# Four-layer graph neural network over a batch of 128-node graphs

A Trainium2 kernel in Tile, and a series of changes to it. Each change is traced through the code, then its result is given.

The kernel sends 128 graphs through two attention layers, a gated recurrent layer and a relational layer, four graphs to a group. Each group runs as three Python generators, `head`, `body` and `tail`; the letters of `PERIOD` interleave their steps so that the work of several groups overlaps. TensorE multiplies into eight PSUM banks, four under the tag `ps` and four under `gate`, while VectorE, ScalarE and GpSimd work on SBUF tiles that share slots by tag. Some transposes run on TensorE; others load rows from DRAM, either an input or a DRAM tile that they were stored to, as 32×32 squares and transpose each square on VectorE. Tile orders all accesses, and a final block under `tc.If(redo > 0)` repeats the batch with four relations if any adjacency value is above 1.

## The inputs

The reference program's inputs, by name, type and shape:

~~~text
x: float32 [128, 128, 256]
adj: int32 [128, 128, 128]
L0_gnn_W: float32 [256, 256]
L0_gnn_a_src: float32 [4, 64]
L0_gnn_a_dst: float32 [4, 64]
L1_gnn_weight: float32 [3, 256, 256]
L1_gnn_w_ih: float32 [768, 256]
L1_gnn_w_hh: float32 [768, 256]
L1_gnn_b_ih: float32 [768]
L1_gnn_b_hh: float32 [768]
L2_gnn_adj: float32 [1]
L2_gnn_weight: float32 [4, 256, 256]
L2_gnn_bias: float32 [256]
L3_gnn_W: float32 [256, 256]
L3_gnn_a: float32 [1, 512]
~~~

## The kernel

This version passes the check below.

~~~python
from contextlib import ExitStack
import concourse.bass as bass
import concourse.tile as tile
from concourse import mybir
from concourse.bass import ts
from concourse.masks import make_identity
from concourse._compat import with_exitstack
F32 = mybir.dt.float32
BF16 = mybir.dt.bfloat16
I32 = mybir.dt.int32
AF = mybir.ActivationFunctionType
ALU = mybir.AluOpType
AX = mybir.AxisListType
P = 128
N = 128
D = 256
C = D // P
H, F = 4, 64
L = 3
R = 4
Q = 32
G = 4
EPS = 1e-5
SLOPE = 0.2
NEG = -1e30
@with_exitstack
def kernel_body(ctx: ExitStack, tc: tile.TileContext, a: dict, out: bass.AP):
    nc = tc.nc
    x, adj = a["x"], a["adj"]
    B = x.shape[0]
    NG = B // G
    cp = ctx.enter_context(tc.tile_pool(name="const", bufs=1))
    sp = ctx.enter_context(tc.tile_pool(name="work", bufs=1))
    dp = ctx.enter_context(tc.tile_pool(name="scratch", bufs=2, space=bass.MemoryType.DRAM))
    pp = ctx.enter_context(tc.tile_pool(name="psum", bufs=4, space=bass.MemoryType.PSUM))
    def bank(*shape, tag="ps"):
        t = pp.tile([P, 512], F32, tag=tag, name=tag)
        n = 1
        for s in shape:
            n *= s
        if len(shape) == 1:
            return t[:, :n]
        names = "abcd"[: len(shape)]
        sizes = {k: s for k, s in zip(names[1:], shape[1:])}
        return t[:, :n].rearrange(f"p ({' '.join(names)}) -> p {' '.join(names)}", **sizes)
    def matmul(ps, lhsT, rhs, start=True, stop=True):
        nc.tensor.matmul(ps, lhsT, rhs, start=start, stop=stop)
    def transpose(ps, src):
        nc.tensor.transpose(ps, src, ident)
    ident = cp.tile([P, P], F32, tag="ident", name="ident")
    make_identity(nc, ident)
    neghalf = cp.tile([P, G], F32, tag="neghalf", name="neghalf")
    nc.gpsimd.memset(neghalf, -0.5)
    negone = cp.tile([P, 1], F32, tag="negone", name="negone")
    nc.gpsimd.memset(negone, -1.0)
    unmet = cp.tile([P, NG], F32, tag="unmet", name="unmet")
    def squares(t, src):
        for b in range(P // Q):
            nc.sync.dma_start(
                t[ts(b, Q)].rearrange("r (i s) -> r i s", s=Q),
                src.rearrange("(i r) m -> r i m", r=Q)[:, :, ts(b, Q)],
            )
    def turned_squares(src, name):
        rows = src.shape[1] * P
        d = dp.tile([rows, P], F32, tag="turn", name=f"d_{name}", bufs=4)
        nc.sync.dma_start(d.rearrange("(k p) m -> p k m", p=P), src)
        t = sp.tile([P, rows], F32, tag="sq", name=f"sq_{name}", bufs=2)
        squares(t, d)
        return t
    def load_adj(g, graphs):
        at = sp.tile([P, G, N], I32, tag="adj", name=f"adj_{g}", bufs=4)
        nc.sync.dma_start(at, adj[graphs].rearrange("g n m -> n g m"))
        return at
    def load_rows(g, graphs):
        xt = sp.tile([P, G, D], F32, tag="x0", name=f"x0_{g}")
        nc.sync.dma_start(xt, x[graphs].rearrange("g n d -> n g d"))
        return xt
    def load_x_squares(g, graphs):
        t = sp.tile([P, C, G * N], F32, tag="x0s", name=f"x0s_{g}")
        for c in range(C):
            squares(t[:, c, :], x[graphs].rearrange("g n d -> (g n) d")[:, ts(c, P)])
        return t
    def load_adj_squares(g, graphs):
        t = sp.tile([P, G * N], I32, tag="adj_s", name=f"adj_s_{g}")
        squares(t, adj[graphs].rearrange("g n m -> (g n) m"))
        return t
    queued = {0: (load_adj(0, slice(0, G)), load_x_squares(0, slice(0, G)))}
    w0 = cp.tile([P, C, D + 2 * H], F32, tag="w0", name="w0")
    nc.sync.dma_start(w0[:, :, :D], a["L0_gnn_W"].rearrange("(c p) o -> p c o", p=P))
    vec = sp.tile([P, 4, D], F32, tag="y", name="vec", bufs=2)
    nc.sync.dma_start(vec[:, 0, :], a["L0_gnn_a_src"].rearrange("h f -> (h f)").partition_broadcast(P))
    nc.sync.dma_start(vec[:, 1, :], a["L0_gnn_a_dst"].rearrange("h f -> (h f)").partition_broadcast(P))
    nc.sync.dma_start(vec[:, 2, :], a["L3_gnn_a"][0, :D].partition_broadcast(P))
    nc.sync.dma_start(vec[:, 3, :], a["L3_gnn_a"][0, D:].partition_broadcast(P))
    w1 = []
    for l, tag in enumerate(("hr", "xb", "x3T")):
        w1.append(sp.tile([P, C, D], F32, tag=tag, name=f"w1_{l}"))
        nc.scalar.dma_start(w1[l], a["L1_gnn_weight"][l].rearrange("(c p) o -> p c o", p=P))
    wih = []
    for e, tag in enumerate(("wh3", "x3")):
        wih.append(sp.tile([P, 3 * D], F32, tag=tag, name=f"wih_{e}"))
        nc.scalar.dma_start(wih[e], a["L1_gnn_w_ih"][e * P : (e + 1) * P, :])
    whh = cp.tile([P, C, 3 * D], F32, tag="whh", name="whh")
    nc.scalar.dma_start(whh, a["L1_gnn_w_hh"].rearrange("(c p) o -> p c o", p=P))
    bih = cp.tile([P, 3 * C], F32, tag="bih", name="bih")
    nc.scalar.dma_start(bih, a["L1_gnn_b_ih"])
    bhh = cp.tile([P, 3 * C], F32, tag="bhh", name="bhh")
    nc.scalar.dma_start(bhh, a["L1_gnn_b_hh"])
    w2 = cp.tile([P, C, D], F32, tag="w2", name="w2")
    def load_w2(t, r):
        nc.scalar.dma_start(t, a["L2_gnn_weight"][r].rearrange("(c p) o -> p c o", p=P))
        return t
    load_w2(w2, 0)
    b2 = cp.tile([P, D], F32, tag="b2", name="b2")
    nc.scalar.dma_start(b2, a["L2_gnn_bias"].partition_broadcast(P))
    w3 = cp.tile([P, C, D + 2], F32, tag="w3", name="w3")
    nc.scalar.dma_start(w3[:, :, :D], a["L3_gnn_W"].rearrange("(c p) o -> p c o", p=P))
    for c in range(C):
        for i in range(4):
            w, nh = (w0, H) if i < 2 else (w3, 1)
            prod = sp.tile([P, D], F32, tag="n", name=f"prod_{c}_{i}", bufs=2)
            nc.vector.tensor_mul(prod, w[:, c, :D], vec[:, i, :])
            lo = D + i % 2 * nh
            nc.vector.tensor_reduce(w[:, c, lo : lo + nh], prod.rearrange("p (h f) -> p h f", h=nh), AX.X, ALU.add)
    identb = cp.tile([P, P], BF16, tag="identb", name="identb")
    nc.vector.tensor_copy(identb, ident)
    picks = {}
    for S in (G * H, G):
        one = sp.tile([3 * S, S], F32, tag="pick", name=f"one_{S}", bufs=2)
        nc.vector.tensor_add(one, ident[: 3 * S, :S], ident[: 3 * S, S : 2 * S])
        nc.vector.tensor_add(one, one, ident[: 3 * S, 2 * S : 3 * S])
        picks[S] = cp.tile([3 * S, S, P], BF16, tag=f"pick{S}", name=f"pick_{S}")
        nc.vector.tensor_copy(picks[S], one.unsqueeze(2).to_broadcast([3 * S, S, P]))
    bhalf = cp.tile([P, 2 * C], F32, tag="bhalf", name="bhalf")
    nc.vector.tensor_add(bhalf, bih[:, : 2 * C], bhh[:, : 2 * C])
    nc.vector.tensor_scalar(bhalf, bhalf, 0.5, None, ALU.mult)
    bhn = cp.tile([P, C], F32, tag="bhn", name="bhn")
    nc.vector.tensor_scalar(bhn, bhh[:, 2 * C :], 0.5, None, ALU.mult)
    wc = cp.tile([P, L, C, 3 * D], F32, tag="wc", name="wc")
    def fold_weights():
        for l in range(L):
            w1T = sp.tile([P, C, D], F32, tag="agT", name=f"w1T_{l}", bufs=4)
            for e in range(C):
                ps = bank(C, P)
                for c in range(C):
                    transpose(ps[:, c, :], w1[l][:, c, ts(e, P)])
                nc.scalar.copy(w1T[:, e, :].rearrange("p (c d) -> p c d", c=C), ps)
            for c in range(C):
                for lo, hi in ((0, 512), (512, 3 * D)):
                    ps = bank(hi - lo)
                    for e in range(C):
                        matmul(ps, w1T[:, e, ts(c, P)], wih[e][:, lo:hi], start=e == 0, stop=e == C - 1)
                    nc.vector.tensor_copy(wc[:, l, c, lo:hi], ps)
    def transposed(src, tag, name, bufs=1):
        t = sp.tile([P, C, G * N], F32, tag=tag, name=name, bufs=bufs)
        for c in range(C):
            ps = bank(G, N)
            for g in range(G):
                transpose(ps[:, g, :], src[:, g, ts(c, P)])
            nc.scalar.copy(t[:, c, :].rearrange("p (g n) -> p g n", g=G), ps)
        return t
    def layernorm(y, tag, name, bufs=1):
        st = sp.tile([P, G, 6], F32, tag="st", name=f"st_{name}", bufs=2)
        mv = sp.tile([P, G, 2], F32, tag="mv", name=f"mv_{name}", bufs=2)
        rs = sp.tile([P, G], F32, tag="rs", name=f"rs_{name}", bufs=2)
        mr = sp.tile([P, G], F32, tag="mr", name=f"mr_{name}", bufs=2)
        o = sp.tile([P, G, D], F32, tag=tag, name=name, bufs=bufs)
        for g in range(G):
            nc.vector.bn_stats(st[:, g, :], y[:, g, :])
        for g in range(G):
            nc.vector.bn_aggr(mv[:, g, :], st[:, g, :])
        nc.vector.tensor_scalar(rs, mv[:, :, 1], EPS, None, ALU.add)
        nc.gpsimd.tensor_tensor(rs, rs, neghalf, ALU.pow)
        nc.vector.scalar_tensor_tensor(mr, mv[:, :, 0], -1.0, rs, ALU.mult, ALU.mult)
        for g in range(G):
            nc.scalar.activation(
                o[:, g, :], y[:, g, :], AF.Identity, bias=mr[:, g : g + 1], scale=rs[:, g : g + 1]
            )
        return o
    def residual_elu(h, xin, name):
        for k in range(0, G, 2):
            s = slice(k, k + 2)
            t = sp.tile([P, 2, D], F32, tag="elu", name=f"elu_{name}_{k}", bufs=3)
            nc.vector.tensor_scalar(t, h[:, s], 0.0, None, ALU.min)
            nc.scalar.activation(t, t, AF.Exp)
            nc.vector.scalar_tensor_tensor(t, h[:, s], 0.0, t, ALU.max, ALU.add)
            nc.vector.scalar_tensor_tensor(h[:, s], t, -1.0, xin[:, s], ALU.add, ALU.add)
        return h
    def softmax_unscaled(em, nm, den, cols):
        nc.vector.scalar_tensor_tensor(em, em, SLOPE, em, ALU.mult, ALU.max)
        nc.vector.tensor_reduce(nm[:, cols], em, AX.X, ALU.max, negate=True)
        for r, i in enumerate(range(cols.start, cols.stop)):
            nc.scalar.activation(
                em[:, r, :], em[:, r, :], AF.Exp, bias=nm[:, i : i + 1], accum_out=den[:, i : i + 1]
            )
    def split(cols, name):
        g, h = cols.shape[1], cols.shape[2]
        t = sp.tile([P, 3, g, h], BF16, tag="split", name=f"split_{name}", bufs=2)
        r = sp.tile([P, g, h], F32, tag="rest", name=f"rest_{name}", bufs=2)
        nc.vector.tensor_copy(t[:, 0], cols)
        nc.vector.tensor_sub(r, cols, t[:, 0])
        nc.vector.tensor_copy(t[:, 1], r)
        nc.vector.tensor_sub(t[:, 2], r, t[:, 1])
        return t.rearrange("p k g h -> p (k g h)")
    def as_rows(cols, name):
        k = cols.shape[1]
        ps = pp.tile([P, 1024], BF16, tag="ps", name="psb")[:k, :N]
        nc.tensor.transpose(ps, cols, identb)
        rows = sp.tile([k, N], BF16, tag="rows", name=f"rows_{name}", bufs=2)
        nc.scalar.copy(rows, ps)
        return rows
    def absent(adj_t, name):
        nbias = sp.tile([P, G, N], F32, tag="nbias", name=f"nbias_{name}", bufs=2)
        nc.vector.tensor_scalar(nbias, adj_t, 0.0, NEG, ALU.is_le, ALU.mult)
        return nbias
    def head(st, inputs):
        g0, graphs = st["g"], st["graphs"]
        adj_t, x0s = inputs()
        st["adj"] = adj_t
        xT = sp.tile([P, C, G * N], F32, tag="x0T", name=f"x0T_{g0}")
        nc.vector.transpose(xT.rearrange("p c m -> p (c m)"), x0s.rearrange("p c m -> p (c m)"))
        if st["relations"] < R:
            above = sp.tile([P, G, N], F32, tag="adj_T", name=f"above_{g0}")
            nc.scalar.activation(above, adj_t, AF.Relu, bias=negone, accum_out=unmet[:, g0 : g0 + 1])
        nbias = absent(adj_t, f"0_{g0}")
        wh = sp.tile([P, G, D + 2 * H], F32, tag="wh0", name=f"wh0_{g0}")
        for g in range(G):
            ps = bank(D + 2 * H)
            for c in range(C):
                matmul(ps, xT[:, c, ts(g, N)], w0[:, c, :], start=c == 0, stop=c == C - 1)
            nc.scalar.copy(wh[:, g, :], ps)
        parts = split(wh[:, :, D + H :], f"0_{g0}")
        yield
        rows = as_rows(parts, f"0_{g0}")
        nm = sp.tile([P, G * H], F32, tag="nm", name=f"nm0_{g0}", bufs=2)
        den = sp.tile([P, G * H], F32, tag="den", name=f"den0_{g0}", bufs=2)
        ems = []
        for k in range(0, G, 2):
            em = sp.tile([P, 2, H, N], F32, tag="em", name=f"em0_{g0}_{k}", bufs=2)
            for g in range(k, k + 2):
                ps = bank(H, N)
                for h in range(H):
                    matmul(ps[:, h, :], picks[G * H][:, g * H + h, :], rows)
                for h in range(H):
                    nc.vector.scalar_tensor_tensor(
                        em[:, g - k, h, :], ps[:, h, :], wh[:, g, D + h : D + h + 1], nbias[:, g, :], ALU.add, ALU.add
                    )
                softmax_unscaled(em[:, g - k], nm, den, slice(g * H, (g + 1) * H))
            ems.append(turned_squares(em.rearrange("p g h n -> p (g h) n"), f"em0_{g0}_{k}"))
        x0 = load_rows(g0, graphs)
        yield
        y = sp.tile([P, G, D], F32, tag="y", name=f"y0_{g0}", bufs=2)
        for k in range(0, G, 2):
            aT = sp.tile([P, 2, H, N], F32, tag="aT", name=f"aT0_{g0}_{k}", bufs=2)
            nc.vector.transpose(aT.rearrange("p g h n -> p (g h n)"), ems[k // 2])
            cols = slice(k * H, (k + 2) * H)
            nc.vector.reciprocal(den[:, cols], den[:, cols])
            ps = bank(2, H, F)
            for i in range(2):
                for h in range(H):
                    matmul(ps[:, i, h, :], aT[:, i, h, :], wh[:, k + i, ts(h, F)])
            nc.vector.tensor_tensor(
                y[:, k : k + 2, :].rearrange("p g (h f) -> p (g h) f", h=H),
                ps.rearrange("p g h f -> p (g h) f"),
                den[:, cols].unsqueeze(2).to_broadcast([P, 2 * H, F]),
                ALU.mult,
            )
            if k + 2 < G:
                yield
        residual_elu(y, x0, f"0_{g0}")
        st["x1"] = layernorm(y, "x1", f"x1_{g0}", bufs=2)
        edge = sp.tile([P, G, N], F32, tag="edge", name=f"edge_{g0}", bufs=2)
        nc.vector.tensor_scalar(edge, adj_t, 0.0, None, ALU.not_equal)
        st["edge"] = edge
        yield
    def neighbours(src, edge, c, name):
        agT = sp.tile([P, G * N], F32, tag="agT", name=name, bufs=4)
        ps = bank(G, N)
        for g in range(G):
            matmul(ps[:, g, :], src[:, g, :], edge[:, g, :])
        nc.vector.tensor_copy(agT, ps.rearrange("p g n -> p (g n)"))
        return agT
    def body(st):
        g0, x1, edge = st["g"], st["x1"], st["edge"]
        hT = transposed(x1, "hT", f"h0T_{g0}", bufs=3)
        agT = [neighbours(x1[:, :, ts(c, P)], edge, c, f"agT0{c}_{g0}") for c in range(C)]
        for l in range(L):
            last = l == L - 1
            hn = sp.tile([P, C, G * N], F32, tag="hT", name=f"h{l + 1}T_{g0}", bufs=3)
            ag_next = []
            def turn(c, hn=hn, ag_next=ag_next, l=l):
                ps = bank(G, N)
                for g in range(G):
                    transpose(ps[:, g, :], hn[:, c, ts(g, N)])
                hN = sp.tile([P, G, N], F32, tag="hN", name=f"h{l + 1}N{c}_{g0}", bufs=2)
                nc.scalar.copy(hN, ps)
                ag_next.append(neighbours(hN, edge, c, f"agT{l + 1}{c}_{g0}"))
            for c in range(C):
                parts = (
                    (0, (whh, wc[:, l])),
                    (1, (whh, wc[:, l])),
                    (2, (whh,)),
                    (2, (wc[:, l],)),
                )
                gates = [bank(G * N, tag="gate") for _ in parts]
                order = [(k, w) for k in range(C) for w in (whh, wc[:, l])]
                cuts = (order[:2], order[2:3], order[3:]) if c == 0 else (order,)
                for some in cuts:
                    for ps, (sel, ws) in zip(gates, parts):
                        for k, w in some:
                            if (w is whh and ws[0] is whh) or (w is not whh and ws[-1] is not whh):
                                first = k == 0 and (w is whh) == (ws[0] is whh)
                                final = k == C - 1 and (w is whh) == (ws[-1] is whh)
                                s = hT[:, k, :] if w is whh else agT[k]
                                matmul(ps, w[:, k, ts(sel * C + c, P)], s, start=first, stop=final)
                    if some is cuts[0] and c == 0 and l > 0:
                        yield
                        turn_last(1)
                rz = sp.tile([P, 2, G * N], F32, tag="rz", name=f"rz{l}{c}_{g0}", bufs=2)
                for sel in range(2):
                    b = bhalf[:, sel * C + c : sel * C + c + 1]
                    nc.scalar.activation(rz[:, sel, :], gates[sel], AF.Tanh, bias=b, scale=0.5)
                n = sp.tile([P, G * N], F32, tag="n", name=f"n{l}{c}_{g0}", bufs=2)
                nc.scalar.activation(n, gates[2], AF.Identity, bias=bhn[:, c : c + 1], scale=0.5)
                nc.vector.scalar_tensor_tensor(n, rz[:, 0, :], 1.0, n, ALU.add, ALU.mult)
                nc.vector.tensor_add(n, n, gates[3])
                nc.scalar.activation(n, n, AF.Tanh, bias=bih[:, 2 * C + c : 2 * C + c + 1])
                d = sp.tile([P, G * N], F32, tag="d", name=f"d{l}{c}_{g0}", bufs=2)
                nc.gpsimd.tensor_sub(d, hT[:, c, :], n)
                nc.vector.scalar_tensor_tensor(d, rz[:, 1, :], 1.0, d, ALU.add, ALU.mult)
                nc.vector.scalar_tensor_tensor(hn[:, c, :], d, 0.5, n, ALU.mult, ALU.add)
                if c == 0:
                    yield
            if not last:
                turn(0)
            turn_last = turn
            hT, agT = hn, ag_next
        st["h"] = hT
        yield
    def tail(st):
        g0, x1, hT, adj_t, relations = st["g"], st["x1"], st["h"], st["adj"], st["relations"]
        adj_s = load_adj_squares(g0, st["graphs"])
        y = sp.tile([P, G, D], F32, tag="y", name=f"y1_{g0}", bufs=2)
        for c in range(C):
            ps = bank(G, N)
            for g in range(G):
                transpose(ps[:, g, :], hT[:, c, ts(g, N)])
            nc.vector.tensor_add(y[:, :, ts(c, P)], ps, x1[:, :, ts(c, P)])
        x2 = layernorm(y, "x2", f"x2_{g0}")
        xb = sp.tile([P, G, D], F32, tag="xb", name=f"xb_{g0}")
        for g in range(G):
            nc.gpsimd.tensor_add(xb[:, g, :], x2[:, g, :], b2)
        yield
        adj_T = sp.tile([P, G, N], I32, tag="adj_T", name=f"adj_T_{g0}")
        nc.vector.transpose(adj_T.rearrange("p g n -> p (g n)"), adj_s)
        y = sp.tile([P, G, D], F32, tag="y", name=f"y2_{g0}", bufs=2)
        step = G // relations
        for k in range(0, G, step):
            rel = sp.tile([P, step, relations, N], F32, tag="rel", name=f"rel_{g0}_{k}")
            for r in range(relations):
                nc.vector.tensor_scalar(rel[:, :, r, :], adj_T[:, k : k + step, :], float(r + 1), None, ALU.is_equal)
            hr = sp.tile([P, C, step, relations, N], F32, tag="hr", name=f"hr_{g0}_{k}")
            for c in range(C):
                ps = bank(step, relations, N)
                for g in range(k, k + step):
                    matmul(ps[:, g - k], x2[:, g, ts(c, P)], rel[:, g - k])
                nc.scalar.copy(hr[:, c], ps)
            if k + step == G:
                yield
            for pair in range(k, k + step, 2):
                graphs = range(pair, min(pair + 2, k + step))
                ps = bank(len(graphs), D)
                for i in graphs:
                    for r in range(relations):
                        w = w2 if r == 0 else load_w2(sp.tile([P, C, D], F32, tag="w2r", name=f"w2r_{r}_{i}"), r)
                        for c in range(C):
                            matmul(
                                ps[:, i - pair, :],
                                hr[:, c, i - k, r, :],
                                w[:, c, :],
                                start=r == 0 and c == 0,
                                stop=r == relations - 1 and c == C - 1,
                            )
                s = slice(graphs.start, graphs.stop)
                nc.vector.tensor_add(y[:, s, :], ps, xb[:, s, :])
        x3 = layernorm(y, "x3", f"x3_{g0}")
        nbias = absent(adj_t, f"3_{g0}")
        yield
        xT = transposed(x3, "x3T", f"x3T_{g0}")
        wh = sp.tile([P, G, D + 2], F32, tag="wh3", name=f"wh3_{g0}")
        for g in range(G):
            ps = bank(D + 2)
            for c in range(C):
                matmul(ps, xT[:, c, ts(g, N)], w3[:, c, :], start=c == 0, stop=c == C - 1)
            nc.scalar.copy(wh[:, g, :], ps)
        parts = split(wh[:, :, D + 1 :], f"3_{g0}")
        yield
        rows = as_rows(parts, f"3_{g0}")
        em = sp.tile([P, G, N], F32, tag="em3", name=f"em3_{g0}")
        nm = sp.tile([P, G], F32, tag="nm", name=f"nm3_{g0}", bufs=2)
        den = sp.tile([P, G], F32, tag="den", name=f"den3_{g0}", bufs=2)
        ps = bank(G, N)
        for g in range(G):
            matmul(ps[:, g, :], picks[G][:, g, :], rows)
        for g in range(G):
            nc.vector.scalar_tensor_tensor(
                em[:, g, :], ps[:, g, :], wh[:, g, D : D + 1], nbias[:, g, :], ALU.add, ALU.add
            )
        softmax_unscaled(em, nm, den, slice(0, G))
        nc.vector.reciprocal(den, den)
        yield
        aT = sp.tile([P, G, N], F32, tag="aT3", name=f"aT3_{g0}")
        ps = bank(G, N)
        for g in range(G):
            transpose(ps[:, g, :], em[:, g, :])
        nc.scalar.copy(aT, ps)
        yield
        y = sp.tile([P, G, D], F32, tag="y", name=f"y3_{g0}", bufs=2)
        for k in range(0, G, 2):
            ps = bank(2, D)
            for g in range(k, k + 2):
                matmul(ps[:, g - k, :], aT[:, g, :], wh[:, g, :D])
            nc.vector.tensor_tensor(
                y[:, k : k + 2, :], ps, den[:, k : k + 2].unsqueeze(2).to_broadcast([P, 2, D]), ALU.mult
            )
        residual_elu(y, x3, f"3_{g0}")
        o = layernorm(y, "o", f"o_{g0}")
        st["store"](o)
        yield
    PERIOD = "btebabtabteebhbth"
    def start(g0):
        st = {"g": g0, "graphs": slice(g0 * G, (g0 + 1) * G), "relations": 1}
        def inputs():
            got = queued.pop(g0)
            if g0 + 1 < NG:
                graphs = slice((g0 + 1) * G, (g0 + 2) * G)
                queued[g0 + 1] = (load_adj(g0 + 1, graphs), load_x_squares(g0 + 1, graphs))
            return got
        def store(o):
            nc.sync.dma_start(out[st["graphs"]].rearrange("g n d -> n g d"), o)
        st["store"] = store
        return st, head(st, inputs)
    def step(gen):
        if gen is not None:
            next(gen, None)
    states, heads = {}, {}
    states[0], heads[0] = start(0)
    step(heads[0])
    step(heads[0])
    fold_weights()
    for _ in heads.pop(0):
        pass
    states[1], heads[1] = start(1)
    step(heads[1])
    step(heads[1])
    t = None
    for p in range(NG + 2):
        b = body(states[p]) if p < NG else None
        e, t = t, tail(states.pop(p - 1)) if 0 < p <= NG else None
        if p + 2 < NG:
            states[p + 2], heads[p + 2] = start(p + 2)
        turns = {"b": b, "h": heads.get(p + 2), "a": heads.pop(p + 1, None), "t": t, "e": e}
        for which in PERIOD:
            step(turns[which])
    total = sp.tile([P, 1], F32, tag="total", name="total")
    nc.vector.tensor_reduce(total, unmet, AX.X, ALU.add)
    ones = sp.tile([P, 1], F32, tag="ones", name="ones")
    nc.vector.memset(ones, 1.0)
    ps = bank(1)
    matmul(ps[:1, :], total, ones)
    again = sp.tile([1, 1], I32, tag="again", name="again")
    nc.vector.tensor_scalar(again, ps[:1, :], 0.0, None, ALU.is_gt)
    redo = nc.values_load(again[:1, :1], min_val=0, max_val=1)
    with tc.If(redo > 0):
        with tc.For_i(0, B, G) as first:
            graphs = bass.ds(first, G)
            def inputs():
                return load_adj("all", graphs), load_x_squares("all", graphs)
            def store(o):
                nc.sync.dma_start(out[graphs].rearrange("g n d -> n g d"), o)
            st = {"g": "all", "graphs": graphs, "relations": R, "store": store}
            for stage in (lambda: head(st, inputs), lambda: body(st), lambda: tail(st)):
                for _ in stage():
                    pass
_INS = [
    "x", "adj", "L0_gnn_W", "L0_gnn_a_src", "L0_gnn_a_dst", "L1_gnn_weight", "L1_gnn_w_ih", "L1_gnn_w_hh",
    "L1_gnn_b_ih", "L1_gnn_b_hh", "L2_gnn_weight", "L2_gnn_bias", "L3_gnn_W", "L3_gnn_a",
]
_OUT = ((128, 128, 256), "float32")
def kernel(**inputs):
    import numpy as _np
    import concourse.bacc as _bacc
    import concourse.tile as _tile
    from concourse import mybir as _mybir
    from concourse.bass_utils import run_bass_kernel_spmd as _run
    laid = {name: _np.asarray(inputs[name]) for name in _INS}
    for name in ("L1_gnn_w_ih", "L1_gnn_w_hh", "L3_gnn_W"):
        laid[name] = laid[name].T
    for name in ("L1_gnn_b_ih", "L1_gnn_b_hh"):
        laid[name] = laid[name].reshape(-1, P).T
    nc = _bacc.Bacc("TRN2", target_bir_lowering=False, num_devices=1)
    arrays, args = {}, {}
    for name in _INS:
        v = _np.ascontiguousarray(laid[name])
        arrays[f"in_{name}_dram"] = v
        args[name] = nc.dram_tensor(
            f"in_{name}_dram", v.shape, _mybir.dt.from_np(v.dtype), kind="ExternalInput"
        ).ap()
    shape, dtype = _OUT
    out = nc.dram_tensor("out_0_dram", shape, _mybir.dt.from_np(_np.dtype(dtype)), kind="ExternalOutput").ap()
    with _tile.TileContext(nc) as tc:
        kernel_body(tc, args, out)
    r = _run(nc, [arrays], core_ids=[0])
    return r.results[0]["out_0_dram"]
~~~

## The check

Each version is built for the chip and then run in the instruction-level simulator with its race detector on. The run must end, and the outputs must be finite and agree with the reference within bounds. A version can fail by a data race (a PSUM bank conflict among them), a semaphore race, a deadlock, NaN or inf, wrong values, a read of memory that it has not written, or a refusal by the build. The simulator fills memory that was never written with NaN and refuses most reads of bytes that still belong to an earlier tile. Tile gives a tile its slot at its first write; tiles of one tag take their slots in the order in which the code first writes them, while other ready work may be reordered; a deadlock over slots is found when the kernel is built.

## Change 1, to the kernel above

~~~diff
--- before.py
+++ after.py
@@ -60,11 +60,15 @@
                 t[ts(b, Q)].rearrange("r (i s) -> r i s", s=Q),
                 src.rearrange("(i r) m -> r i m", r=Q)[:, :, ts(b, Q)],
             )
-    def turned_squares(src, name):
-        rows = src.shape[1] * P
+    def turned_squares(name, *parts):
+        rows = sum(part.shape[1] for part in parts) * P
         d = dp.tile([rows, P], F32, tag="turn", name=f"d_{name}", bufs=4)
-        nc.sync.dma_start(d.rearrange("(k p) m -> p k m", p=P), src)
-        t = sp.tile([P, rows], F32, tag="sq", name=f"sq_{name}", bufs=2)
+        lo = 0
+        for part in parts:
+            hi = lo + part.shape[1] * P
+            nc.sync.dma_start(d[lo:hi].rearrange("(k p) m -> p k m", p=P), part)
+            lo = hi
+        t = sp.tile([P, rows], F32, tag="sq", name=f"sq_{name}", bufs=4)
         squares(t, d)
         return t
     def load_adj(g, graphs):
@@ -151,13 +155,9 @@
                     for e in range(C):
                         matmul(ps, w1T[:, e, ts(c, P)], wih[e][:, lo:hi], start=e == 0, stop=e == C - 1)
                     nc.vector.tensor_copy(wc[:, l, c, lo:hi], ps)
-    def transposed(src, tag, name, bufs=1):
+    def transposed(squares, tag, name, bufs=1):
         t = sp.tile([P, C, G * N], F32, tag=tag, name=name, bufs=bufs)
-        for c in range(C):
-            ps = bank(G, N)
-            for g in range(G):
-                transpose(ps[:, g, :], src[:, g, ts(c, P)])
-            nc.scalar.copy(t[:, c, :].rearrange("p (g n) -> p g n", g=G), ps)
+        nc.vector.transpose(t.rearrange("p c m -> p (c m)"), squares)
         return t
     def layernorm(y, tag, name, bufs=1):
         st = sp.tile([P, G, 6], F32, tag="st", name=f"st_{name}", bufs=2)
@@ -217,8 +217,7 @@
         g0, graphs = st["g"], st["graphs"]
         adj_t, x0s = inputs()
         st["adj"] = adj_t
-        xT = sp.tile([P, C, G * N], F32, tag="x0T", name=f"x0T_{g0}")
-        nc.vector.transpose(xT.rearrange("p c m -> p (c m)"), x0s.rearrange("p c m -> p (c m)"))
+        xT = transposed(x0s.rearrange("p c m -> p (c m)"), "x0T", f"x0T_{g0}")
         if st["relations"] < R:
             above = sp.tile([P, G, N], F32, tag="adj_T", name=f"above_{g0}")
             nc.scalar.activation(above, adj_t, AF.Relu, bias=negone, accum_out=unmet[:, g0 : g0 + 1])
@@ -246,7 +245,7 @@
                         em[:, g - k, h, :], ps[:, h, :], wh[:, g, D + h : D + h + 1], nbias[:, g, :], ALU.add, ALU.add
                     )
                 softmax_unscaled(em[:, g - k], nm, den, slice(g * H, (g + 1) * H))
-            ems.append(turned_squares(em.rearrange("p g h n -> p (g h) n"), f"em0_{g0}_{k}"))
+            ems.append(turned_squares(f"em0_{g0}_{k}", em.rearrange("p g h n -> p (g h) n")))
         x0 = load_rows(g0, graphs)
         yield
         y = sp.tile([P, G, D], F32, tag="y", name=f"y0_{g0}", bufs=2)
@@ -269,6 +268,7 @@
                 yield
         residual_elu(y, x0, f"0_{g0}")
         st["x1"] = layernorm(y, "x1", f"x1_{g0}", bufs=2)
+        st["x1s"] = turned_squares(f"x1_{g0}", *(st["x1"][:, :, ts(c, P)] for c in range(C)))
         edge = sp.tile([P, G, N], F32, tag="edge", name=f"edge_{g0}", bufs=2)
         nc.vector.tensor_scalar(edge, adj_t, 0.0, None, ALU.not_equal)
         st["edge"] = edge
@@ -282,7 +282,7 @@
         return agT
     def body(st):
         g0, x1, edge = st["g"], st["x1"], st["edge"]
-        hT = transposed(x1, "hT", f"h0T_{g0}", bufs=3)
+        hT = transposed(st["x1s"], "hT", f"h0T_{g0}", bufs=3)
         agT = [neighbours(x1[:, :, ts(c, P)], edge, c, f"agT0{c}_{g0}") for c in range(C)]
         for l in range(L):
             last = l == L - 1
@@ -339,13 +339,13 @@
         yield
     def tail(st):
         g0, x1, hT, adj_t, relations = st["g"], st["x1"], st["h"], st["adj"], st["relations"]
+        h3s = turned_squares(f"h3_{g0}", hT.rearrange("p c (g n) -> p (c g) n", g=G))
         adj_s = load_adj_squares(g0, st["graphs"])
+        h3 = sp.tile([P, C, G, P], F32, tag="x2", name=f"h3_{g0}")
+        nc.vector.transpose(h3.rearrange("p c g m -> p (c g m)"), h3s)
         y = sp.tile([P, G, D], F32, tag="y", name=f"y1_{g0}", bufs=2)
-        for c in range(C):
-            ps = bank(G, N)
-            for g in range(G):
-                transpose(ps[:, g, :], hT[:, c, ts(g, N)])
-            nc.vector.tensor_add(y[:, :, ts(c, P)], ps, x1[:, :, ts(c, P)])
+        rows_of = "p g (c m) -> p g c m"
+        nc.gpsimd.tensor_add(y.rearrange(rows_of, c=C), h3.rearrange("p c g m -> p g c m"), x1.rearrange(rows_of, c=C))
         x2 = layernorm(y, "x2", f"x2_{g0}")
         xb = sp.tile([P, G, D], F32, tag="xb", name=f"xb_{g0}")
         for g in range(G):
@@ -384,9 +384,10 @@
                 s = slice(graphs.start, graphs.stop)
                 nc.vector.tensor_add(y[:, s, :], ps, xb[:, s, :])
         x3 = layernorm(y, "x3", f"x3_{g0}")
+        x3s = turned_squares(f"x3_{g0}", *(x3[:, :, ts(c, P)] for c in range(C)))
         nbias = absent(adj_t, f"3_{g0}")
         yield
-        xT = transposed(x3, "x3T", f"x3T_{g0}")
+        xT = transposed(x3s, "x3T", f"x3T_{g0}")
         wh = sp.tile([P, G, D + 2], F32, tag="wh3", name=f"wh3_{g0}")
         for g in range(G):
             ps = bank(D + 2)
@@ -427,7 +428,7 @@
         o = layernorm(y, "o", f"o_{g0}")
         st["store"](o)
         yield
-    PERIOD = "btebabtabteebhbth"
+    PERIOD = "btebabtatbeebhbth"
     def start(g0):
         st = {"g": g0, "graphs": slice(g0 * G, (g0 + 1) * G), "relations": 1}
         def inputs():
~~~

The change replaces TensorE transposes of `x1`, the final `h` and `x3` with a DRAM round trip through `turned_squares` and a VectorE block transpose, gives `sq` four slots and reorders `PERIOD`. Two things are to be checked: whether the rows written to `d` part by part match the layout each reader of `transposed` and `h3` expects, and whether every `sq` tile gets a slot without waiting on a later one.

For `x1` and `x3` the parts are `[:, :, ts(c, P)]` with `part.shape[1]` 4, so part c starts at row c*512 of `d`. Row c*512 + g*128 + n then holds features c*128 to c*128 + 127 of node n. `squares` and the VectorE transpose turn rows into columns, which gives `t[q, c, g*128 + n]` = feature c*128 + q, the order the matmuls read. For `h3s`, row (c*4 + g)*128 + m holds `hT[m, c, g*128 + n]` over n, so `h3[n, c, g, m]` is feature c*128 + m, and `rows_of` pairs it with the same feature of `x1`.

A period opens with three live `sq` tiles: `x1s` and the next group's two `em0` tiles. Through `b`, first `t`, both `a`, third and fourth `t` and last `h` the count runs 2, 3, 2, 1, 0, 1, 2, 1, 3, under four slots. Besides that of the prefetched `x0s`, which the transpose in the same `head` step ends, one wait points forward: `x3` has one slot, read by the older tail in its last `e`. The only `sq` tile first written between is `x3s`, which that `e` does not need, and that `e` takes the `y` slot which `y2` leaves free. No circle forms.

Verdict: it passes the check.

Result: the version passed the check.

## Change 2, on top of change 1

~~~diff
--- before.py
+++ after.py
@@ -282,7 +282,7 @@
         return agT
     def body(st):
         g0, x1, edge = st["g"], st["x1"], st["edge"]
-        hT = transposed(st["x1s"], "hT", f"h0T_{g0}", bufs=3)
+        hT = transposed(x1, "hT", f"h0T_{g0}", bufs=3)
         agT = [neighbours(x1[:, :, ts(c, P)], edge, c, f"agT0{c}_{g0}") for c in range(C)]
         for l in range(L):
             last = l == L - 1
~~~

The change makes `body` build `hT` by handing `x1` itself to `transposed`, in place of `st["x1s"]`. Two things are to be checked: whether `x1` has the shape and 32×32 block arrangement from which `nc.vector.transpose` yields the full transpose in `hT`, and whether the `sq` slot of `x1s`, still written in `head`, is released without that reader.

`layernorm` leaves `x1` as [128, 4, 256] with the node on the partition: column g*256 + d of partition n is feature d of graph g. `transposed` issues one VectorE transpose, which by the Trainium skill's page "VectorE: DVE Perf Modes" turns 32×32 blocks independently. Both sides hold 1024 elements per partition, so it runs. `hT[q, c, g*128 + n]` must be feature c*128 + q of node n. Partition 0, column 32 needs node 32, feature 0, and receives node 0, feature 32. Partition 0, column 512 needs graph 0, feature 128, and receives graph 2, feature 0. Of 128 blocks only eight land right, four at c = 0, g = 0 and four at c = 1, g = 3.

`x1s` is still written in `head`. Its remaining accessors are the four DMAs of `squares`, so its `sq` slot is released once they complete, and nothing stalls.

The run ends, but layer 0 takes the misplaced values through `s = hT[:, k, :] if w is whh else agT[k]` and `nc.gpsimd.tensor_sub(d, hT[:, c, :], n)`, so the output is wrong.

Verdict: it gives wrong values.

Result: the version gave wrong values.

~~~text
output 0 (128, 128, 256): relative error 4.904e-01 (under 2e-2 is asked for); farthest at (53, 1, 125): -0.26621371507644653 for 2.756901264190674
~~~

## Change 3, to the kernel above

~~~diff
--- before.py
+++ after.py
@@ -151,13 +151,9 @@
                     for e in range(C):
                         matmul(ps, w1T[:, e, ts(c, P)], wih[e][:, lo:hi], start=e == 0, stop=e == C - 1)
                     nc.vector.tensor_copy(wc[:, l, c, lo:hi], ps)
-    def transposed(src, tag, name, bufs=1):
+    def transposed(squares, tag, name, bufs=1):
         t = sp.tile([P, C, G * N], F32, tag=tag, name=name, bufs=bufs)
-        for c in range(C):
-            ps = bank(G, N)
-            for g in range(G):
-                transpose(ps[:, g, :], src[:, g, ts(c, P)])
-            nc.scalar.copy(t[:, c, :].rearrange("p (g n) -> p g n", g=G), ps)
+        nc.vector.transpose(t.rearrange("p c m -> p (c m)"), squares)
         return t
     def layernorm(y, tag, name, bufs=1):
         st = sp.tile([P, G, 6], F32, tag="st", name=f"st_{name}", bufs=2)
~~~

The change rewrites `transposed` to issue one VectorE transpose of its argument in place of per-graph TensorE transposes and ScalarE copies, leaving its callers as they are. Two things are to be checked: whether the `x1` and `x3` that callers pass are already arranged in the 32×32 squares this transpose needs, and whether their shape and graph/feature order agree with the flattened `t`.

`x1` and `x3` come from `layernorm`, which writes `o[:, g, :]` with one node per partition; no `squares` DMA has rearranged them. By the Trainium skill's page "VectorE: DVE Perf Modes" the VectorE transpose works on 32×32 blocks only, so an element stays within its group of 32 partitions. `x1[32, 0, 0]` is on partition 32 and can land only on partitions 32 to 63. The matmuls expect feature 0 on partition 0, so node 32 never arrives where `hT[0, 0, 32]` must hold it. That place receives node 0, feature 32.

The source has shape [128, 4, 256], flat column g*256 + d; the flattened `t` has column c*512 + g*128 + n. Each counts 1024 elements, so the sizes agree and the instruction runs, but the orders differ. Column 512 of `t` means c = 1, g = 0, while source column 512 is graph 2, feature 0.

`hT` enters the recurrent layer in `body`, and `xT`, built from `x3`, enters the last attention layer through `w3`. Both hold features of the wrong nodes and graphs, so the output values are wrong.

Verdict: it gives wrong values.

Result: the version gave wrong values.

~~~text
output 0 (128, 128, 256): relative error 7.247e-01 (under 2e-2 is asked for); farthest at (50, 115, 38): 1.9626944065093994 for -2.0059852600097656
~~~

## Change 4, on top of change 1

~~~diff
--- before.py
+++ after.py
@@ -428,7 +428,7 @@
         o = layernorm(y, "o", f"o_{g0}")
         st["store"](o)
         yield
-    PERIOD = "btebabtatbeebhbth"
+    PERIOD = "btebabtabteebhbth"
     def start(g0):
         st = {"g": g0, "graphs": slice(g0 * G, (g0 + 1) * G), "relations": 1}
         def inputs():
~~~

The change swaps two adjacent letters of `PERIOD`, so that the fourth `body` step is traced before the third `tail` step. Two things are to be checked: whether the four `sq` slots still serve `x1s`, `x3s`, `h3s` and the `em0` tiles in the new order without a circular wait, and whether tiles of `ps` and `y` are still released before later first writes need them.

A period opens with three live `sq` tiles: `x1s` of the group in `body` and the next group's two `em0` tiles. The first `b` reads `x1s` (2), the first `t` writes and reads `h3s` (3, 2), the two `a` steps read the `em0` pair and write the next `x1s` (1, 0, 1). The fourth `b` touches no `sq` tile. The third `t` writes `x3s` (2), the fourth reads it (1), and the last `h` writes two `em0` tiles (3). Four slots cover every first write.

Each `ps` bank is written and drained within its own step. `y1` ends in the first `t` and `y0` in the second `a`, so `y2` in the third `t` finds a free slot. Besides that of the prefetched `x0s`, which the transpose in the same `head` step ends, one wait points forward: `x3` has `bufs=1`, and its older tile is last read by `residual_elu` in the third `e`, two letters after the third `t`. Until then `y2` stays held; `y3` in that `e` takes the other of two `y` slots. Neither `e` step after that `t` needs the new `x3` or an `sq` slot, so the wait ends and no circle closes.

Verdict: it passes the check.

Result: the version passed the check.

## Change 5, on top of change 1

~~~diff
--- before.py
+++ after.py
@@ -339,13 +339,13 @@
         yield
     def tail(st):
         g0, x1, hT, adj_t, relations = st["g"], st["x1"], st["h"], st["adj"], st["relations"]
-        h3s = turned_squares(f"h3_{g0}", hT.rearrange("p c (g n) -> p (c g) n", g=G))
         adj_s = load_adj_squares(g0, st["graphs"])
-        h3 = sp.tile([P, C, G, P], F32, tag="x2", name=f"h3_{g0}")
-        nc.vector.transpose(h3.rearrange("p c g m -> p (c g m)"), h3s)
         y = sp.tile([P, G, D], F32, tag="y", name=f"y1_{g0}", bufs=2)
-        rows_of = "p g (c m) -> p g c m"
-        nc.gpsimd.tensor_add(y.rearrange(rows_of, c=C), h3.rearrange("p c g m -> p g c m"), x1.rearrange(rows_of, c=C))
+        for c in range(C):
+            ps = bank(G, N)
+            for g in range(G):
+                transpose(ps[:, g, :], hT[:, c, ts(g, N)])
+            nc.vector.tensor_add(y[:, :, ts(c, P)], ps, x1[:, :, ts(c, P)])
         x2 = layernorm(y, "x2", f"x2_{g0}")
         xb = sp.tile([P, G, D], F32, tag="xb", name=f"xb_{g0}")
         for g in range(G):
~~~

The change makes `tail` transpose `hT` on TensorE into PSUM and add `x1` on VectorE, dropping the `h3s` round trip and the `h3` tile. Two things are to be checked: whether the `ps` banks and `hT` slots are freed in an order that lets `body` and `tail` both proceed, and whether `y` receives each graph's rows and column chunk in the layout `layernorm` reads.

In a period's first `b`, `h0T` and `h1T` of the new group are first written while the older group's last `hT` is still live: three tiles in three slots. The next letter, `t`, reads that last `hT`, so the slot is back before the third `b` writes `h2T`. This `t` fills one `ps` bank per c with four transposes, and `nc.vector.tensor_add(y[:, :, ts(c, P)], ps, x1[:, :, ts(c, P)])` drains it in the same step. It reads only `x1` and `hT`, both written earlier, and the `y` slots come back from earlier steps. No bank or slot waits on later work here.

`hT[m, c, g*128 + n]` becomes `ps[n, g, m]`. Four transposes of 128 fp32 columns fill the 2 KiB bank, and by the Trainium skill's page "PSUM — Partial Sum Buffer" transposes sharing a bank are safe because nothing accumulates. The add places feature c*128 + m of node n, graph g, beside the same feature of `x1`. Both chunks precede `nc.vector.bn_stats(st[:, g, :], y[:, g, :])`, so `layernorm` reads all 256 features in order.

Verdict: it passes the check.

Result: the version passed the check.
